# Re-timing of the phase-1 software pipeline: tail stages 1 and 2 one slot earlier, context transposes over two slots, ScalarE order of softmax and probability copies

A Trainium2 kernel in raw Bass, reviewed for correctness before it was run.

## The reference

~~~python
import numpy as np
import jax
import jax.numpy as jnp
def _softmax(x, axis=-1):
    return jax.nn.softmax(x, axis=axis)
def _gelu(x):
    return jax.nn.gelu(x, approximate=True)
def _silu(x):
    return jax.nn.silu(x)
def _sigmoid(x):
    return jax.nn.sigmoid(x)
def _layernorm(x, axis=-1, eps=1e-05):
    m = jnp.mean(x, axis=axis, keepdims=True)
    v = jnp.var(x, axis=axis, keepdims=True)
    return (x - m) / jnp.sqrt(v + eps)
def _scatter_add(tgt, idx, src, axis=0):
    return tgt.at[idx].add(src)
def _segment_sum(src, seg, n):
    return jax.ops.segment_sum(src, seg, n)
kernel_name = 'mk_flamingo_gated_d2_seqx_r4_ef8174'
def setup_inputs(seed: int=0):
    np.random.seed(seed)
    _w = jnp.asarray
    def _rec_inputs():
        import jax
        import jax.numpy as jnp
        _rk = jax.random.key(seed)
        x = -0.0002928 + 1 * jax.random.normal(jax.random.fold_in(_rk, 1), (16, 112, 256), jnp.float32)
        _lenS = 112 - jax.random.randint(jax.random.fold_in(_rk, 7), (16,), 0, max(1, 112 // 4) + 1, jnp.int32)
        _lenS2 = 375 - jax.random.randint(jax.random.fold_in(_rk, 8), (16,), 0, max(1, 375 // 4) + 1, jnp.int32)
        _ctx_1024P = jax.random.normal(jax.random.fold_in(_rk, 11), (16, 16, 256), jnp.float32)
        _ctx_1024c = jax.random.dirichlet(jax.random.fold_in(_rk, 511), 0.3 * jnp.ones((16,), jnp.float32), (16, 375))
        _ctx_1024t = jnp.einsum('bsk,bkd->bsd', _ctx_1024c, _ctx_1024P)
        _ctx_1024t = _ctx_1024t * jax.lax.rsqrt(jnp.mean(jnp.square(_ctx_1024t)) + 1e-12) * 0.953939
        ctx_1024 = 4.13588e-05 + 0.999923 * (_ctx_1024t + 0.3 * jax.random.normal(jax.random.fold_in(_rk, 611), (16, 375, 256), jnp.float32))
        _g = jax.random.normal(jax.random.fold_in(_rk, 9001), (2, 2), jnp.float32)
        _g = jnp.sign(_g) * jnp.maximum(jnp.abs(_g), 1.0) + (_g == 0) * 1.0
        g_xattn = _g[0]
        g_ffn = _g[1]
        return (x, ctx_1024, g_xattn, g_ffn)
    x, ctx_1024, g_xattn, g_ffn = _rec_inputs()
    def _L0_xattn_setup():
        import jax, jax.numpy as jnp
        import numpy as np
        DIM = 256
        NUM_HEADS = 16
        DIM_HEAD = 64
        INNER = NUM_HEADS * DIM_HEAD
        SCALE = DIM_HEAD ** (-0.5)
        def _layernorm(x, gamma, beta, eps=1e-05):
            mu = jnp.mean(x, axis=-1, keepdims=True)
            var = jnp.mean(jnp.square(x - mu), axis=-1, keepdims=True)
            return (x - mu) * jax.lax.rsqrt(var + eps) * gamma + beta
        key = jax.random.key(seed)
        ks = jax.random.split(key, 8)
        B, SQ, SK = (2, 512, 1024)
        x = jax.random.normal(ks[0], (B, SQ, DIM), dtype=jnp.float32)
        context = jax.random.normal(ks[1], (B, SK, DIM), dtype=jnp.float32)
        ln_gamma = jnp.ones((DIM,), jnp.float32)
        ln_beta = jnp.zeros((DIM,), jnp.float32)
        w_q = jax.random.normal(ks[2], (DIM, INNER), dtype=jnp.float32) / np.sqrt(DIM)
        w_kv = jax.random.normal(ks[3], (DIM, 2 * INNER), dtype=jnp.float32) / np.sqrt(DIM)
        w_out = jax.random.normal(ks[4], (INNER, DIM), dtype=jnp.float32) / np.sqrt(INNER)
        b_out = jnp.zeros((DIM,), jnp.float32)
        gate = jnp.array([0.5], jnp.float32)
        return {'x': x, 'context': context, 'ln_gamma': ln_gamma, 'ln_beta': ln_beta, 'w_q': w_q, 'w_kv': w_kv, 'w_out': w_out, 'b_out': b_out, 'gate': gate}
    _L0_xattn_all = _L0_xattn_setup()
    _L0_xattn_in = {k: v for k, v in _L0_xattn_all.items() if k in ('ln_gamma', 'ln_beta', 'w_q', 'w_kv', 'w_out', 'b_out', 'gate')}
    del _L0_xattn_all
    def _L0_ffn_setup():
        import jax, jax.numpy as jnp
        import numpy as np
        B, N, D = (4, 512, 256)
        SPARSITY = 0.01
        key = jax.random.key(seed)
        k1, k2, k3 = jax.random.split(key, 3)
        x = jax.random.normal(k1, (B, N, D), dtype=jnp.float32)
        spatial = jax.random.normal(k2, (D, D), dtype=jnp.float32) * 0.02
        freq = jnp.fft.fft(spatial, axis=-1)
        k = int(D * SPARSITY)
        mag = jnp.abs(freq)
        kth = jax.lax.top_k(mag, k)[0][:, -1:]
        w_sparse = jnp.where(mag >= kth, freq, 0.0 + 0j)
        bias = jax.random.normal(k3, (D,), dtype=jnp.float32) * 0.01
        return {'x': x, 'w_freq_real': jnp.real(w_sparse).astype(jnp.float32), 'w_freq_imag': jnp.imag(w_sparse).astype(jnp.float32), 'bias': bias}
    _L0_ffn_all = _L0_ffn_setup()
    _L0_ffn_in = {k: v for k, v in _L0_ffn_all.items() if k in ('w_freq_real', 'w_freq_imag', 'bias')}
    del _L0_ffn_all
    def _L1_xattn_setup():
        import jax, jax.numpy as jnp
        import numpy as np
        B, S, D_IN, D_MODEL = (4, 512, 256, 256)
        key = jax.random.key(seed)
        ks = jax.random.split(key, 9)
        return {'q': jax.random.normal(ks[0], (B, S, D_IN), jnp.float32), 'k': jax.random.normal(ks[1], (B, S, D_IN), jnp.float32), 'v': jax.random.normal(ks[2], (B, S, D_IN), jnp.float32), 'Wq': jax.random.normal(ks[3], (D_IN, D_MODEL), jnp.float32) * 0.02, 'bq': jax.random.normal(ks[4], (D_MODEL,), jnp.float32) * 0.02, 'Wk': jax.random.normal(ks[5], (D_IN, D_MODEL), jnp.float32) * 0.02, 'bk': jax.random.normal(ks[6], (D_MODEL,), jnp.float32) * 0.02, 'Wv': jax.random.normal(ks[7], (D_IN, D_MODEL), jnp.float32) * 0.02, 'bv': jax.random.normal(ks[8], (D_MODEL,), jnp.float32) * 0.02}
    _L1_xattn_all = _L1_xattn_setup()
    _L1_xattn_in = {k: v for k, v in _L1_xattn_all.items() if k in ('Wq', 'bq', 'Wk', 'bk', 'Wv', 'bv')}
    del _L1_xattn_all
    def _L1_ffn_setup():
        import jax, jax.numpy as jnp
        import numpy as np
        ALPHA = 1.702
        LIMIT = 7.0
        EPS = 1e-05
        E = 16
        K = 4
        def _swiglu(h):
            x_glu = jnp.minimum(h[..., ::2], LIMIT)
            x_lin = jnp.clip(h[..., 1::2], LIMIT, LIMIT)
            return x_glu * jax.nn.sigmoid(ALPHA * x_glu) * (x_lin + 1.0)
        key = jax.random.key(seed)
        ks = jax.random.split(key, 7)
        B, T, H, I = (1, 512, 256, 256)
        x = jax.random.normal(ks[0], (B, T, H), jnp.float32)
        scale = jnp.ones((H,), jnp.float32)
        gate_w = jax.random.normal(ks[1], (E, H), jnp.float32) * 0.02
        gate_b = jnp.zeros((E,), jnp.float32)
        mlp1_w = jax.random.normal(ks[2], (E, 2 * I, H), jnp.float32) * 0.02
        mlp1_b = jax.random.normal(ks[3], (E, 2 * I), jnp.float32) * 0.02
        mlp2_w = jax.random.normal(ks[4], (E, H, I), jnp.float32) * 0.02
        mlp2_b = jax.random.normal(ks[5], (E, H), jnp.float32) * 0.02
        return dict(x=x, scale=scale, gate_w=gate_w, gate_b=gate_b, mlp1_w=mlp1_w, mlp1_b=mlp1_b, mlp2_w=mlp2_w, mlp2_b=mlp2_b)
    _L1_ffn_all = _L1_ffn_setup()
    _L1_ffn_in = {k: v for k, v in _L1_ffn_all.items() if k in ('scale', 'gate_w', 'gate_b', 'mlp1_w', 'mlp1_b', 'mlp2_w', 'mlp2_b')}
    del _L1_ffn_all
    return {'x': x, 'ctx_1024': ctx_1024, 'g_xattn': g_xattn, 'g_ffn': g_ffn, 'L0_xattn_ln_gamma': _L0_xattn_in['ln_gamma'], 'L0_xattn_ln_beta': _L0_xattn_in['ln_beta'], 'L0_xattn_w_q': _L0_xattn_in['w_q'], 'L0_xattn_w_kv': _L0_xattn_in['w_kv'], 'L0_xattn_w_out': _L0_xattn_in['w_out'], 'L0_xattn_b_out': _L0_xattn_in['b_out'], 'L0_xattn_gate': _L0_xattn_in['gate'], 'L0_ffn_w_freq_real': _L0_ffn_in['w_freq_real'], 'L0_ffn_w_freq_imag': _L0_ffn_in['w_freq_imag'], 'L0_ffn_bias': _L0_ffn_in['bias'], 'L1_xattn_Wq': _L1_xattn_in['Wq'], 'L1_xattn_bq': _L1_xattn_in['bq'], 'L1_xattn_Wk': _L1_xattn_in['Wk'], 'L1_xattn_bk': _L1_xattn_in['bk'], 'L1_xattn_Wv': _L1_xattn_in['Wv'], 'L1_xattn_bv': _L1_xattn_in['bv'], 'L1_ffn_scale': _L1_ffn_in['scale'], 'L1_ffn_gate_w': _L1_ffn_in['gate_w'], 'L1_ffn_gate_b': _L1_ffn_in['gate_b'], 'L1_ffn_mlp1_w': _L1_ffn_in['mlp1_w'], 'L1_ffn_mlp1_b': _L1_ffn_in['mlp1_b'], 'L1_ffn_mlp2_w': _L1_ffn_in['mlp2_w'], 'L1_ffn_mlp2_b': _L1_ffn_in['mlp2_b']}
def reference(x, ctx_1024, g_xattn, g_ffn, L0_xattn_ln_gamma, L0_xattn_ln_beta, L0_xattn_w_q, L0_xattn_w_kv, L0_xattn_w_out, L0_xattn_b_out, L0_xattn_gate, L0_ffn_w_freq_real, L0_ffn_w_freq_imag, L0_ffn_bias, L1_xattn_Wq, L1_xattn_bq, L1_xattn_Wk, L1_xattn_bk, L1_xattn_Wv, L1_xattn_bv, L1_ffn_scale, L1_ffn_gate_w, L1_ffn_gate_b, L1_ffn_mlp1_w, L1_ffn_mlp1_b, L1_ffn_mlp2_w, L1_ffn_mlp2_b):
    import jax
    import jax.numpy as jnp
    def _L0_xattn_ref(x, context, ln_gamma, ln_beta, w_q, w_kv, w_out, b_out, gate):
        import jax, jax.numpy as jnp
        import numpy as np
        DIM = 256
        NUM_HEADS = 16
        DIM_HEAD = 64
        INNER = NUM_HEADS * DIM_HEAD
        SCALE = DIM_HEAD ** (-0.5)
        def _layernorm(x, gamma, beta, eps=1e-05):
            mu = jnp.mean(x, axis=-1, keepdims=True)
            var = jnp.mean(jnp.square(x - mu), axis=-1, keepdims=True)
            return (x - mu) * jax.lax.rsqrt(var + eps) * gamma + beta
        B, SQ, _ = x.shape
        SK = context.shape[1]
        xn = _layernorm(x, ln_gamma, ln_beta)
        q = (xn @ w_q).reshape(B, SQ, NUM_HEADS, DIM_HEAD)
        kv = context @ w_kv
        k, v = jnp.split(kv, 2, axis=-1)
        k = k.reshape(B, SK, NUM_HEADS, DIM_HEAD)
        v = v.reshape(B, SK, NUM_HEADS, DIM_HEAD)
        scores = jnp.einsum('bqhd,bkhd->bhqk', q * SCALE, k)
        attn = jax.nn.softmax(scores, axis=-1)
        out = jnp.einsum('bhqk,bkhd->bqhd', attn, v).reshape(B, SQ, INNER)
        out = out @ w_out + b_out
        return out * jnp.tanh(gate[0])
    def _L0_ffn_ref(x, w_freq_real, w_freq_imag, bias):
        import jax, jax.numpy as jnp
        import numpy as np
        B, N, D = (4, 512, 256)
        SPARSITY = 0.01
        w = jax.lax.complex(w_freq_real, w_freq_imag)
        x_freq = jnp.fft.fft(x, axis=-1)
        y_freq = jnp.einsum('bnd,do->bno', x_freq, w)
        y = jnp.real(jnp.fft.ifft(y_freq, axis=-1))
        return y + bias
    def _L1_xattn_ref(q, k, v, Wq, bq, Wk, bk, Wv, bv):
        import jax, jax.numpy as jnp
        import numpy as np
        B, S, D_IN, D_MODEL = (4, 512, 256, 256)
        qp = jnp.einsum('bsd,de->bse', q, Wq) + bq
        kp = jnp.einsum('bsd,de->bse', k, Wk) + bk
        vp = jnp.einsum('bsd,de->bse', v, Wv) + bv
        scale = 1.0 / jnp.sqrt(jnp.asarray(kp.shape[-1], jnp.float32))
        logits = jnp.einsum('bqe,bke->bqk', qp, kp) * scale
        attn = jax.nn.softmax(logits, axis=-1)
        return jnp.einsum('bqk,bke->bqe', attn, vp)
    def _L1_ffn_ref(x, scale, gate_w, gate_b, mlp1_w, mlp1_b, mlp2_w, mlp2_b):
        import jax, jax.numpy as jnp
        import numpy as np
        ALPHA = 1.702
        LIMIT = 7.0
        EPS = 1e-05
        E = 16
        K = 4
        def _swiglu(h):
            x_glu = jnp.minimum(h[..., ::2], LIMIT)
            x_lin = jnp.clip(h[..., 1::2], LIMIT, LIMIT)
            return x_glu * jax.nn.sigmoid(ALPHA * x_glu) * (x_lin + 1.0)
        t = x * jax.lax.rsqrt(jnp.mean(x * x, axis=-1, keepdims=True) + EPS) * scale
        g = jnp.einsum('bth,eh->bte', t, gate_w) + gate_b
        vals, idx = jax.lax.top_k(g, K)
        w = jax.nn.softmax(vals, axis=-1)
        route = jnp.sum(jax.nn.one_hot(idx, E, dtype=t.dtype) * w[..., None], axis=-2)
        route_e = jnp.moveaxis(route, -1, 0)
        def step(acc, p):
            w1, b1, w2, b2, r = p
            h = jnp.einsum('bth,ih->bti', t, w1) + b1
            s = _swiglu(h)
            y = jnp.einsum('bti,hi->bth', s, w2) + b2
            return (acc + r[..., None] * y, None)
        acc, _ = jax.lax.scan(step, jnp.zeros_like(x), (mlp1_w, mlp1_b, mlp2_w, mlp2_b, route_e))
        return x + acc
    x = x + jnp.tanh(g_xattn[0]) * _L0_xattn_ref(_layernorm(x, axis=-1), ctx_1024, L0_xattn_ln_gamma, L0_xattn_ln_beta, L0_xattn_w_q, L0_xattn_w_kv, L0_xattn_w_out, L0_xattn_b_out, L0_xattn_gate)
    x = x + jnp.tanh(g_ffn[0]) * _L0_ffn_ref(_layernorm(x, axis=-1), L0_ffn_w_freq_real, L0_ffn_w_freq_imag, L0_ffn_bias)
    x = x + jnp.tanh(g_xattn[1]) * _L1_xattn_ref(_layernorm(x, axis=-1), ctx_1024, ctx_1024, L1_xattn_Wq, L1_xattn_bq, L1_xattn_Wk, L1_xattn_bk, L1_xattn_Wv, L1_xattn_bv)
    x = x + jnp.tanh(g_ffn[1]) * _L1_ffn_ref(_layernorm(x, axis=-1), L1_ffn_scale, L1_ffn_gate_w, L1_ffn_gate_b, L1_ffn_mlp1_w, L1_ffn_mlp1_b, L1_ffn_mlp2_w, L1_ffn_mlp2_b)
    return x
_drawn_inputs = setup_inputs
def setup_inputs(seed=0):
    import zlib
    import numpy as np
    out = dict(_drawn_inputs(seed))
    spreads = {'g_ffn': (-1.0, 0.2),
     'L0_xattn_ln_gamma': (1.0, 0.2),
     'L0_xattn_ln_beta': (0.0, 0.1),
     'L0_xattn_b_out': (0.0, 0.1),
     'L1_ffn_scale': (1.0, 0.2),
     'L1_ffn_gate_b': (0.0, 0.1)}
    factors = {'L1_xattn_bq': 25.011, 'L1_xattn_bk': 64.0, 'L1_ffn_mlp2_b': 2.745}
    for name, (base, spread) in spreads.items():
        noise = np.random.default_rng([zlib.crc32(name.encode()), seed]).standard_normal(out[name].shape)
        drawn = base * np.exp(spread * noise) if base else spread * noise
        out[name] = jnp.asarray(drawn.astype(out[name].dtype))
    for name, factor in factors.items():
        out[name] = (out[name] * factor).astype(out[name].dtype)
    return out
~~~

## The kernel before

This version passed the check below.

Parts that the change does not touch are left out, as marked.

~~~python
from contextlib import ExitStack
import numpy as np
import concourse.bass as bass
from concourse import mybir
F32 = mybir.dt.float32
F32R = mybir.dt.float32r
ALU = mybir.AluOpType
ACT = mybir.ActivationFunctionType
AX = mybir.AxisListType
B, TQ, D = 16, 112, 256
SK = 375
KT = D // 128
NH, DH = 16, 64
NP = NH // 2
INNER = NH * DH
KEYT, NKEY = 125, 3
SKE = SK + 1
NE, TOPK = 16, 4
HID = 256
CB = 4
NC = B // CB
CT = CB * TQ
EPS = 1e-5
ALPHA, LIMIT = 1.702, 7.0
# ... lines 25 to 37 left out
class Step:
    def __init__(self, reg, off, par, heads=True, tail=True, load=True):
        self.reg, self.off, self.par = reg, off, par
        self.heads, self.tail, self.load = heads, tail, load
    def before(self):
        return Step(self.reg, self.off - 1, 1 - self.par)
    def after(self):
        return Step(self.reg, self.off + 1, 1 - self.par)
    def index(self):
        return self.off if self.reg is None else self.reg + self.off
def pipeline(eng, body, n):
# ... lines 49 to 64 left out
def build(nc, x, ctx, g_xattn, g_ffn, ln_gamma, ln_beta, w_q, w_kv, w_out, b_out, gate, w_re, w_im,
# ... lines 66 to 68 left out
    with top:
        def sb(name, shape, dt=F32, scope=top):
            return scope.enter_context(nc.sbuf_tensor(name, shape, dt))
        def sem(name):
            return top.enter_context(nc.semaphore(name))
# ... lines 74 to 80 left out
        psum = [top.enter_context(nc.psum_tensor(f"bank{i}", [128, 512], F32)) for i in range(8)]
# ... lines 82 to 85 left out
def phase1(nc, sb, event, sem, psum, ident, acc, tT_hi, tT_lo, route, x, ctx, g_xattn, g_ffn,
# ... lines 87 to 89 left out
    with scope:
# ... lines 91 to 103 left out
        GAMMA, BETA, BQ, BK, RMS = range(5)
# ... lines 105 to 152 left out
        KV = [psum[0], psum[1]]
        S = [psum[2], psum[3]]
        PT = [psum[4], psum[5]]
        OT = psum[6]
        TL = psum[7]
# ... lines 158 to 174 left out
        e_xn = event("e_xn", 1)
        e_s = event("e_s", NH)
        e_max = event("e_max", NH)
        e_exp = event("e_exp", NH)
        e_rinv = event("e_rinv", NH)
        e_prob = event("e_prob", NH)
        e_pt_pe = event("e_pt_pe", NH)
        e_pt = event("e_pt", NH)
        e_o = event("e_o", NH)
        e_oT = event("e_oT", NP)
        e_xb0 = event("e_xb0", 1)
        e_ch = event("e_ch", 11)
        e_tl = event("e_tl", 14)
        e_tl_act = event("e_tl_act", 7)
        e_tl_dve = event("e_tl_dve", 9)
        e_mv_t = event("e_mv_t", 4)
# ... lines 191 to 205 left out
        PASSES = ((0, 0), (0, 1), (1, 0))
        ctxT = (ctxT_hi, ctxT_lo)
        wkv = (wkv_hi, wkv_lo)
        kk = (k_hi, k_lo)
        qq = (q_hi, q_lo)
        qk = (qk_hi, qk_lo)
        USES = ["x"] * KT + ["q"] + ["c"] * KT + ["k"] * 2 + ["q"] + ["v0", "v1"] * NKEY + ["k"] * (NP - 2)
        ACT_READS = [int(u != "v1") for u in USES]
        DVE_READS = [int(u not in ("v0", "x")) for u in USES]
        USE_X, USE_C, USE_V = USES.index("x"), USES.index("c"), USES.index("v0")
        USE_Q = [n for n, u in enumerate(USES) if u == "q"]
        USE_K = [n for n, u in enumerate(USES) if u == "k"]
        def wait_kv_free(eng, step, n):
            last, shift = (n - 2, 0) if n >= 2 else (n - 2 + len(USES), -1)
            if ACT_READS[last]:
                e_kv_act.wait(eng, step, sum(ACT_READS[:last + 1]), shift)
            if DVE_READS[last]:
                e_kv_dve.wait(eng, step, sum(DVE_READS[:last + 1]), shift)
        TL_READ = {0: (0, 1), 1: (1, 1), 2: (1, 2), 3: (2, 2), 4: (3, 2), 5: (4, 3), 6: (5, 4),
                   7: (6, 4), 8: (6, 5), 9: (6, 6), 10: (7, 6), 11: (7, 7), 12: (7, 8), 13: (7, 9)}
        SLOT = {1: 0, 2: 1, 3: 3, 4: 4, 5: 5, 6: 6, 7: 8, 8: 9, 9: 10, 10: 13, 11: 14, 12: 16, 13: 17}
        STAGE = {s: n for n, s in SLOT.items()}
        SLOTS = NH + 3
        AT_STATS, AT_XN, AT_X, AT_CTX, AT_K, AT_Q = (7, 8), 9, 11, 13, (14, 15), (12, 16)
        LAG_T, LAG_O = 2, 3
        stage = v[:, :, :].rearrange("p a n -> p (a n)").rearrange("p (s n) -> p s n", n=D)
        gw_in = cmp_a[0:NE, :, :].rearrange("p a b -> p (a b)")
        dft_ab = [ctx_in[:, 1, 0:KT, :],
                  prob[:, :, :].rearrange("p a n -> p (a n)")[:, 0:KT * D].rearrange("p (k n) -> p k n", k=KT)]
        ST_WK, ST_RE, ST_IM, ST_COS, ST_SIN, ST_NSIN = 0, 2, 4, 6, 8, 10
        block = scope.enter_context(nc.Block())
        @block.sync
        def _(eng):
            def load(dst, src, s):
                eng.dma_start(dst, src).then_inc(s, 16)
            def wide(a):
                return a.rearrange("(k p) n -> p k n", p=128)
            load(acc[:, :, :].rearrange("p b d -> p (b d)").rearrange("p (k n) -> p k n", k=KT),
                 wide(w_kv), ld_wkv)
            load(stage[:, ST_WK:ST_WK + KT, :], wide(Wk1), ld_stage)
            load(stage[:, ST_RE:ST_RE + KT, :], wide(w_re), ld_stage)
            load(stage[:, ST_IM:ST_IM + KT, :], wide(w_im), ld_stage)
# ... lines 248 to 255 left out
        N_STAGE, N_W, N_VEC = 7, 5, 12
        @block.gpsimd
        def _(eng):
# ... lines 259 to 263 left out
            def load_ctx(b, par):
                eng.dma_start(ctx_in[0:KEYT, par, :, :],
                              ctx[bass.ds(b, 1), :, :].rearrange("b (k t) d -> t (b k) d", t=KEYT)
                              ).then_inc(e_ctx.handle, 16)
            for n, value in enumerate((-0.5, EPS, 1.5)):
                eng.memset(consts[:, n:n + 1], value)
            eng.memset(ident[:, :], 0.0).then_inc(s_ident, 1)
            eng.memset(earlier[:, :, :], 1.0).then_inc(s_zero, 1)
            eng.wait_ge(s_ident, 1)
            eng.affine_select(out=ident[:, :], in_=ident[:, :], compare_op=ALU.not_equal, fill=1.0,
                              base=0, pattern=[[-1, 128]], channel_multiplier=1).then_inc(s_ident, 1)
            eng.wait_ge(s_zero, 1)
# ... lines 276 to 312 left out
            def body(st):
# ... lines 314 to 323 left out
                for s in range(SLOTS):
                    if s == SLOT[8] + 1 and st.load:
                        if st.tail:
                            e_tl.wait(eng, tb, 9)
                        else:
                            e_s.wait(eng, st, s)
                        load_ctx(st.after().index(), 1 - st.par)
                    if st.tail:
                        if s == SLOT[2]:
                            e_mv_t.wait(eng, tb, 2)
                            power(lt[8], lt[9], e_rs_t)
                            e_xb.done(eng.tensor_tensor(xb2[:, :], x2[:, :], rows[0:TQ, 2, :], ALU.add))
                        if s == SLOT[9]:
                            e_mv_t.wait(eng, tb, 3)
                            power(lt[8], lt[9], e_rs_t)
                        if s == SLOT[9] + 1:
                            e_mv_t.wait(eng, tb, 4)
                            power(lt[20], lt[21], e_rs_t)
# ... lines 342 to 346 left out
                            e_xb.done(eng.tensor_tensor(xm[:, :], xm[:, :], x3[:, :], ALU.add))
                        if s == SLOT[10]:
                            at = bass.ds(tb.index() * TQ, TQ)
                            e_tl_act.wait(eng, tb, TL_READ[10][0])
                            pt(eng.tensor_copy(tT_hi[:, :, at], tf[:, :, :]))
                            pt.wait(tb)
                            e_tT.done(eng.tensor_tensor(tT_lo[:, :, at], tf[:, :, :],
                                                        tT_hi[:, :, at].bitcast(F32), ALU.subtract))
                        if s == SLOT[12]:
                            e_route.wait(eng, tb, 1)
                            e_route_c.done(eng.tensor_copy(
                                route[:, :, bass.ds(tb.index(), 1)].rearrange("t e b -> t (e b)"),
                                rk[:, 2, :]))
                    if st.load:
# ... lines 361 to 364 left out
            pipeline(eng, body, B)
        @block.scalar
        def _(eng):
            eng.wait_ge(ld_vec, 16 * N_VEC)
            eng.activation(gt[:, 0:5], gates[:, :], ACT.Tanh).then_inc(s_gates, 1)
            eng.wait_ge(ld_wkv, 16)
            eng.activation(wkv_hi[:, :, :].rearrange("p k n -> p (k n)"),
                           acc[:, :, :].rearrange("p b d -> p (b d)"), ACT.Copy).then_inc(s_wkv, 1)
            eng.wait_ge(s_rows, 1)
            eng.wait_ge(s_zero, 2)
            def read_kv(step, n):
                assert ACT_READS[n]
                e_kv_pe.wait(eng, step, n + 1)
                return KV[n % 2]
            def key_hi(step, p):
                bank = read_kv(step, USE_K[p])
                e_kv_act.done(eng.activation(k_hi[:, p, :], bank[:, 0:SKE], ACT.Copy))
            def ahead(nx, s):
                if s == AT_CTX:
                    for k in range(KT):
                        bank = read_kv(nx, USE_C + k)
                        e_kv_act.done(eng.activation(ctxT_hi[:, nx.par, k, 0:SK], bank[:, 0:SK],
                                                     ACT.Copy))
                if s == AT_X:
                    for k in range(KT):
                        bank = read_kv(nx, USE_X + k)
                        e_kv_act.done(eng.activation(xnT[:, k, :], bank[:, 0:TQ], ACT.Identity,
                                                     bias=cols[:, BETA, k:k + 1],
                                                     scale=cols[:, GAMMA, k:k + 1]))
                if s in AT_K:
                    key_hi(nx, AT_K.index(s))
                if s in AT_Q:
                    n = AT_Q.index(s)
                    bank = read_kv(nx, USE_Q[n])
                    pairs = slice(n * NP // 2, (n + 1) * NP // 2)
                    for half in range(2):
                        rows_ = slice(64 * half, 64 * half + 64)
                        last = eng.activation(
                            q_hi[rows_, pairs, half, :],
                            bank[rows_, 0:NP // 2 * TQ].rearrange("p (a t) -> p a t", t=TQ),
                            ACT.Copy, scale=scale_h)
                    e_kv_act.done(last)
            def body(st):
                tb = st.before()
                if st.heads:
                    for j in range(NKEY):
                        bank = read_kv(st, USE_V + 2 * j)
                        e_kv_act.done(eng.activation(v[0:KEYT, j, 0:512], bank[0:KEYT, :], ACT.Copy))
                for s in range(SLOTS + 1):
                    if s >= 1:
                        read(st, s - 1)
                    if st.heads and s < NH:
                        e_max.wait(eng, st, s + 1)
                        e_pt_pe.wait(eng, st, s - 1)
                        e_exp.done(eng.activation(prob[0:TQ, s % 2, :], S[s % 2][0:TQ, 0:SK], ACT.Exp,
                                                  bias=negmax[:, s:s + 1], accum_out=rowsum[:, s:s + 1]))
                    if st.heads and LAG_T <= s < NH + LAG_T:
                        h = s - LAG_T
                        e_pt_pe.wait(eng, st, h + 1)
                        e_o.wait(eng, st, h - 1)
                        e_pt.done(eng.activation(probT[:, h % 2, :, :].rearrange("p k t -> p (k t)"),
                                                 PT[h % 2][0:KEYT, 0:NKEY * TQ], ACT.Copy))
                    if st.tail:
                        if s == SLOT[6] + 1:
                            e_bias1.wait(eng, tb, 1)
                            e_tl_act.done(eng.activation(prob1[:, :], TL[0:TQ, 0:SK], ACT.Exp,
                                                         bias=sm1[:, 3:4], accum_out=sm1[:, 4:5]))
                        if s == SLOT[11] + 1:
                            e_gmax.wait(eng, tb, 1)
                            e_gexp.done(eng.activation(rk[:, 1, :], gl[:, :], ACT.Exp, bias=rs[:, 0:1]))
            def read(st, s):
                tb = st.before()
                if st.heads and s % 2 == 0 and s // 2 + 2 < NP:
                    key_hi(st, s // 2 + 2)
                if st.tail:
                    if s in (SLOT[1], SLOT[3]):
                        e_tl.wait(eng, tb, STAGE[s] + 1)
                        e_tl_act.done(eng.activation(nT[:, :, :].rearrange("p k t -> p (k t)"),
                                                     TL[:, 0:KT * TQ], ACT.Copy))
                    if s == SLOT[4]:
                        e_tl.wait(eng, tb, 5)
                        for k in range(KT):
                            last = eng.activation(q1T[:, k, :], TL[:, k * TQ:(k + 1) * TQ],
                                                  ACT.Identity, bias=cols[:, BQ, k:k + 1],
                                                  scale=scale_1)
                        e_tl_act.done(last)
                    if s == SLOT[5]:
                        e_tl.wait(eng, tb, 6)
                        e_tl_act.done(eng.activation(qk_hi[:, :, :].rearrange("p k t -> p (k t)"),
                                                     TL[:, 0:KT * TQ], ACT.Copy))
                    if s == SLOT[7]:
                        e_tl.wait(eng, tb, 8)
                        e_tl_act.done(eng.activation(prob1T[:, :, :].rearrange("p k t -> p (k t)"),
                                                     TL[0:KEYT, 0:NKEY * TQ], ACT.Copy))
                    if s == SLOT[10]:
                        e_tl.wait(eng, tb, 11)
                        e_tT.wait(eng, tb, 1, -1)
                        for k in range(KT):
                            last = eng.activation(tf[:, k, :], TL[:, k * TQ:(k + 1) * TQ],
                                                  ACT.Copy, scale=cols[:, RMS, k:k + 1])
                        e_tl_act.done(last)
                if st.load:
                    ahead(st.after(), s)
# ... lines 468 to 471 left out
        def _(eng):
# ... lines 473 to 479 left out
            eng.tensor_tensor(wkv_lo[:, :, :].rearrange("p k n -> p (k n)"),
                              acc[:, :, :].rearrange("p b d -> p (b d)"),
                              wkv_hi[:, :, :].bitcast(F32).rearrange("p k n -> p (k n)"),
                              ALU.subtract).then_inc(s_wkv_lo, 1)
            eng.wait_ge(s_su_pe, 1)
            eng.tensor_copy(wk1T[:, :, :].rearrange("p k n -> p (k n)"), KV[0][:, :])
            eng.tensor_copy(gwT[:, :, :].rearrange("p k n -> p (k n)"), KV[1][:, 0:KT * NE]
                            ).then_inc(s_su, 1)
            for n in range(2):
# ... lines 489 to 494 left out
            eng.wait_ge(s_zero, 2)
            def read_kv(step, n):
                assert DVE_READS[n]
                e_kv_pe.wait(eng, step, n + 1)
                if ACT_READS[n]:
                    e_kv_act.wait(eng, step, sum(ACT_READS[:n + 1]))
                return KV[n % 2]
            def key_lo(step, p):
                bank = read_kv(step, USE_K[p])
                e_kv_dve.done(eng.tensor_tensor(k_lo[:, p, :], bank[:, 0:SKE],
                                                k_hi[:, p, :].bitcast(F32), ALU.subtract))
            def value(step, j):
                bank = read_kv(step, USE_V + 2 * j + 1)
                e_kv_dve.done(eng.tensor_copy(v[0:KEYT, j, 512:1024], bank[0:KEYT, :]))
            def stats(chain, step, src, at, e_done, squares=False):
                chain(eng.bn_stats(at[:, 0:6], src))
# ... lines 511 to 529 left out
            def norm(dst, src, at):
                return eng.tensor_scalar(dst, src, at[:, 6:7], at[:, 9:10], ALU.subtract, ALU.mult)
            lh = [ln_h[:, 0:12], ln_h[:, 12:24]]
            lt = [ln_t[:, 0:12], ln_t[:, 12:24]]
            def ahead(nx, s, ch):
                if s == AT_STATS[0]:
                    e_x.wait(eng, nx, 1)
                    stats(ch, nx, x_in[:, nx.par, :], lh[0], e_mv_h)
                if s == AT_STATS[1]:
                    e_rs_h.wait(eng, nx, 1)
                    refine(ch, nx, lh[0])
                    ch(norm(n0[:, :], x_in[:, nx.par, :], lh[0]))
                    ch.wait(nx)
                    stats(ch, nx, n0[:, :], lh[1], e_mv_h)
                if s == AT_XN:
                    e_rs_h.wait(eng, nx, 2)
                    refine(ch, nx, lh[1])
                    e_xn.done(norm(xn[:, :], n0[:, :], lh[1]))
                if s == AT_CTX:
                    for k in range(KT):
                        bank = read_kv(nx, USE_C + k)
                        e_kv_dve.done(eng.tensor_tensor(ctxT_lo[:, nx.par, k, 0:SK], bank[:, 0:SK],
                                                        ctxT_hi[:, nx.par, k, 0:SK].bitcast(F32),
                                                        ALU.subtract))
                if s in AT_K:
                    key_lo(nx, AT_K.index(s))
                if s in AT_Q:
                    n = AT_Q.index(s)
                    bank = read_kv(nx, USE_Q[n])
                    pairs = slice(n * NP // 2, (n + 1) * NP // 2)
                    for half in range(2):
                        rows_ = slice(64 * half, 64 * half + 64)
                        last = eng.scalar_tensor_tensor(
                            q_lo[rows_, pairs, half, :],
                            bank[rows_, 0:NP // 2 * TQ].rearrange("p (a t) -> p a t", t=TQ),
                            scale_h, q_hi[rows_, pairs, half, :].bitcast(F32),
                            ALU.mult, ALU.subtract)
                    e_kv_dve.done(last)
            def body(st):
                tb = st.before()
                ch, ct = Chain(eng, e_ch), Chain(eng, e_ct)
                if st.heads:
                    value(st, 0)
                if st.tail:
                    e_tl.wait(eng, tb, 1)
                    e_xb0.wait(eng, tb, 1)
                    e_xb.wait(eng, tb, 3, -1)
                    e_tl_dve.done(eng.scalar_tensor_tensor(x1[:, :], TL[0:TQ, 0:D], gt[0:TQ, 5:6],
                                                           xb0[:, tb.par, :], ALU.mult, ALU.add))
                    e_tl_dve.wait(eng, tb, 1)
                    stats(ct, tb, x1[:, :], lt[0], e_mv_t)
                if st.heads:
                    value(st, 1)
                if st.tail:
                    e_rs_t.wait(eng, tb, 1)
                    refine(ct, tb, lt[0])
                    e_n.done(norm(n1[:, :], x1[:, :], lt[0]))
                if st.heads:
                    value(st, 2)
                for s in range(SLOTS + 1):
                    if st.heads:
                        if s > LAG_O + 1 and (s - LAG_O) % 2 == 0:
                            p = (s - LAG_O) // 2 - 1
                            e_o.wait(eng, st, 2 * p + 2)
                            e_oT.done(eng.tensor_copy(oT[:, p, :], OT[:, 0:TQ]))
                        if 1 <= s <= NH:
                            e_exp.wait(eng, st, s)
                            e_rinv.done(eng.reciprocal(rinv[:, s - 1:s], rowsum[:, s - 1:s]))
                        if s < NH:
                            e_s.wait(eng, st, s + 1)
                            e_max.done(eng.tensor_reduce(negmax[:, s:s + 1], S[s % 2][0:TQ, 0:SK], AX.X,
                                                         ALU.max, negate=True))
                        if 1 <= s <= NH:
                            e_rinv.wait(eng, st, s)
                            e_prob.done(eng.tensor_scalar(prob[0:TQ, (s - 1) % 2, :],
# ... lines 605 to 613 left out
                assert ch.n in (0, e_ch.per) and ct.n in (0, e_ct.per), (ch.n, ct.n)
            def tail(tb, s, ct):
                if s == SLOT[2]:
                    e_tl.wait(eng, tb, 3)
                    e_xb.wait(eng, tb, 1)
                    e_tl_dve.done(eng.scalar_tensor_tensor(x2[:, :], TL[0:TQ, 0:D], gt[0:TQ, 2:3],
# ... lines 620 to 626 left out
                if s == SLOT[5]:
                    e_tl.wait(eng, tb, 6)
                    e_tl_act.wait(eng, tb, TL_READ[5][0])
                    eng.tensor_copy(sm1[:, 0:1], TL[0:TQ, 256:257])
                    e_tl_dve.done(eng.tensor_tensor(
                        qk_lo[:, :, :].rearrange("p k t -> p (k t)"), TL[:, 0:KT * TQ],
                        qk_hi[:, :, :].bitcast(F32).rearrange("p k t -> p (k t)"), ALU.subtract))
                if s == SLOT[6]:
                    e_tl.wait(eng, tb, 7)
                    e_tl_dve.done(eng.tensor_reduce(sm1[:, 1:2], TL[0:TQ, 0:SK], AX.X, ALU.max))
                    e_tl_dve.wait(eng, tb, TL_READ[6][1])
# ... lines 638 to 641 left out
                if s == SLOT[6] + 1:
                    e_tl_act.wait(eng, tb, TL_READ[6][0])
                    ct(eng.reciprocal(sm1[:, 5:6], sm1[:, 4:5]))
                    ct.wait(tb)
                    ct(eng.tensor_tensor(sm1[:, 6:7], sm1[:, 5:6], gt[0:TQ, 1:2], ALU.mult))
                if s == SLOT[8]:
                    e_tl.wait(eng, tb, 9)
                    e_tl_dve.done(eng.tensor_copy(cT[:, :, :].rearrange("p k t -> p (k t)"),
                                                  TL[:, 0:KT * TQ]))
                if s == SLOT[9]:
                    e_tl.wait(eng, tb, 10)
                    e_xb.wait(eng, tb, 2)
                    ct.wait(tb)
# ... lines 655 to 668 left out
                if s == SLOT[11]:
                    e_tl.wait(eng, tb, 12)
                    e_tl_dve.done(eng.tensor_tensor(gl[:, :], TL[0:TQ, 0:NE], gbrow[0:TQ, :],
                                                    ALU.add))
# ... lines 673 to 695 left out
                if s == SLOT[12]:
                    e_tl.wait(eng, tb, 13)
                    e_tl_dve.done(eng.tensor_copy(rT[:, :], TL[0:NE, 0:TQ]))
                if s == SLOT[13]:
                    e_tl.wait(eng, tb, 14)
                    e_xb.wait(eng, tb, 3)
                    e_tl_dve.done(eng.tensor_tensor(
# ... lines 703 to 709 left out
        def _(eng):
# ... lines 711 to 719 left out
            last.then_inc(s_su_pe, 1)
            def square(bank, terms):
                for m in range(KT):
                    n = 0
# ... lines 724 to 752 left out
            def key(step, p):
                n = USE_K[p]
                wait_kv_free(eng, step, n)
                e_kv_pe.done(split_product(
                    KV[n % 2][:, 0:SKE], lambda i, k: wkv[i][:, k, p * 128:(p + 1) * 128],
                    lambda j, k: ctxT[j][:, step.par, k, :]))
            def tail(tb, n):
                if n == 0:
                    e_oT.wait(eng, tb, NP)
                    e_tl_dve.wait(eng, tb, TL_READ[13][1], -1)
                else:
                    a, d = TL_READ[n - 1]
                    if n == 1 or TL_READ[n - 2][0] != a:
                        if a:
                            e_tl_act.wait(eng, tb, a)
                    if n == 1 or TL_READ[n - 2][1] != d:
                        e_tl_dve.wait(eng, tb, d)
# ... lines 770 to 773 left out
                if n in (1, 3, 10):
                    e_n.wait(eng, tb, {1: 1, 3: 2, 10: 3}[n])
                    src = {1: n1, 3: n2, 10: tn}[n]
                    for k in range(KT):
                        last = eng.transpose(TL[:, k * TQ:(k + 1) * TQ],
                                             src[:, k * 128:(k + 1) * 128], ident[0:TQ, 0:TQ])
                if n == 2:
                    for k in range(KT):
                        last = eng.matmul(TL[0:TQ, 0:D], nT[:, k, :], fmix[:, k, :], start=(k == 0),
                                          stop=(k == KT - 1))
                if n == 4:
                    for m in range(KT):
                        for k in range(KT):
                            last = eng.matmul(TL[:, m * TQ:(m + 1) * TQ],
                                              wq1[:, k, m * 128:(m + 1) * 128], nT[:, k, :],
                                              start=(k == 0), stop=(k == KT - 1))
                if n == 5:
                    for k in range(KT):
                        eng.matmul(TL[0:TQ, 256:257], q1T[:, k, :], cols[:, BK, k:k + 1],
                                   start=(k == 0), stop=(k == KT - 1))
                    for m in range(KT):
                        for k in range(KT):
                            last = eng.matmul(TL[:, m * TQ:(m + 1) * TQ],
                                              wk1T[:, k, m * 128:(m + 1) * 128], q1T[:, k, :],
                                              start=(k == 0), stop=(k == KT - 1))
                if n == 6:
                    last = split_product(TL[0:TQ, 0:SKE], lambda i, k: qk[i][:, k, :],
                                         lambda j, k: ctxT[j][:, tb.par, k, :])
                if n == 7:
                    for k in range(NKEY):
                        last = eng.transpose(TL[0:KEYT, k * TQ:(k + 1) * TQ],
                                             prob1[:, k * KEYT:(k + 1) * KEYT], ident[0:TQ, 0:TQ])
                if n == 8:
                    for m in range(KT):
                        for k in range(NKEY):
                            last = eng.matmul(TL[:, m * TQ:(m + 1) * TQ],
                                              ctx_in[0:KEYT, tb.par, k, m * 128:(m + 1) * 128],
                                              prob1T[:, k, :], start=(k == 0), stop=(k == NKEY - 1))
                if n == 9:
                    for k in range(KT):
                        last = eng.matmul(TL[0:TQ, 0:D], cT[:, k, :], wv1[:, k, :], start=(k == 0),
                                          stop=(k == KT - 1))
                if n == 11:
                    for k in range(KT):
                        last = eng.matmul(TL[0:TQ, 0:NE], tf[:, k, :], gwT[:, k, :], start=(k == 0),
                                          stop=(k == KT - 1))
                if n == 12:
                    e_route.wait(eng, tb, 1)
                    last = eng.transpose(TL[0:NE, 0:TQ], rk[:, 2, :], ident[0:TQ, 0:TQ])
                if n == 13:
                    last = eng.matmul(TL[0:TQ, 0:D], rT[:, :], b2[:, :], start=True, stop=True)
                e_tl.done(last)
            def ahead(nx, s):
                if s == AT_CTX:
                    e_ctx.wait(eng, nx, 1)
                    for k in range(KT):
                        wait_kv_free(eng, nx, USE_C + k)
                        for j in range(NKEY):
                            last = eng.transpose(KV[(USE_C + k) % 2][:, j * KEYT:(j + 1) * KEYT],
                                                 ctx_in[0:KEYT, nx.par, j, k * 128:(k + 1) * 128],
                                                 ident[0:KEYT, 0:KEYT])
                        e_kv_pe.done(last)
                if s == AT_X:
                    e_xn.wait(eng, nx, 1)
                    for k in range(KT):
                        wait_kv_free(eng, nx, USE_X + k)
                        e_kv_pe.done(eng.transpose(KV[(USE_X + k) % 2][:, 0:TQ], xn[:, k * 128:(k + 1) * 128],
                                                   ident[0:TQ, 0:TQ]))
                if s in AT_K:
                    if s == AT_K[0]:
                        e_kv_dve.wait(eng, nx, sum(DVE_READS[:USE_C + KT]))
                    key(nx, AT_K.index(s))
                if s in AT_Q:
                    n = AT_Q.index(s)
                    if n == 0:
                        e_kv_act.wait(eng, nx, sum(ACT_READS[:USE_X + KT]))
                    wait_kv_free(eng, nx, USE_Q[n])
                    for a in range(NP // 2):
                        p = n * NP // 2 + a
                        for k in range(KT):
                            last = eng.matmul(KV[USE_Q[n] % 2][:, a * TQ:(a + 1) * TQ],
                                              wq[:, k, p * 128:(p + 1) * 128], xnT[:, k, :],
                                              start=(k == 0), stop=(k == KT - 1))
                    e_kv_pe.done(last)
            def body(st):
                tb = st.before()
                for n in range(2 * NKEY):
                    j, half = n // 2, n % 2
                    if n == 2 and st.tail:
                        tail(tb, 0)
                    if not st.heads:
                        continue
                    wait_kv_free(eng, st, USE_V + n)
                    e_kv_pe.done(split_product(
                        KV[(USE_V + n) % 2][0:KEYT, :],
                        lambda i, k: ctxT[i][:, st.par, k, j * KEYT:(j + 1) * KEYT],
                        lambda jj, k: wkv[jj][:, k, INNER + half * 512:INNER + (half + 1) * 512]))
                for s in range(SLOTS):
                    if st.heads and s < NH:
                        p, half = s // 2, s % 2
                        if half == 0:
                            n = max(USE_Q[1], USE_K[p])
                            e_kv_dve.wait(eng, st, sum(DVE_READS[:n + 1]))
                        e_exp.wait(eng, st, *((s - 1, 0) if s >= 2 else (NH + s - 1, -1)))
                        for n, (i, j) in enumerate(PASSES):
                            last = eng.matmul(S[s % 2][0:TQ, 0:SKE], qq[i][:, p, half, :], kk[j][:, p, :],
                                              start=(n == 0), stop=(n == len(PASSES) - 1))
                        e_s.done(last)
                    if st.heads and LAG_T <= s < NH + LAG_T:
                        h = s - LAG_T
                        e_prob.wait(eng, st, h + 1)
                        e_pt.wait(eng, st, *((h - 1, 0) if h >= 2 else (NH + h - 1, -1)))
                        for k in range(NKEY):
                            last = eng.transpose(PT[h % 2][0:KEYT, k * TQ:(k + 1) * TQ],
                                                 prob[0:TQ, h % 2, k * KEYT:(k + 1) * KEYT],
                                                 ident[0:TQ, 0:TQ])
                        e_pt_pe.done(last)
                    if st.heads and LAG_O <= s < NH + LAG_O:
                        h = s - LAG_O
                        p, half = h // 2, h % 2
                        e_pt.wait(eng, st, h + 1)
                        if half == 0:
                            e_oT.wait(eng, st, p)
                        for k in range(NKEY):
                            last = eng.matmul(
                                OT[64 * half:64 * half + 64, 0:TQ],
                                v[0:KEYT, k, h * DH:(h + 1) * DH], probT[:, h % 2, k, :],
                                start=(k == 0), stop=(k == NKEY - 1))
                        e_o.done(last)
                    if st.heads and s % 2 == 0 and s // 2 + 2 < NP:
                        key(st, s // 2 + 2)
                    if st.load:
                        ahead(st.after(), s)
                    if st.tail and s in STAGE:
                        tail(tb, STAGE[s])
            for s in range(SLOTS):
                ahead(Step(None, 0, 0), s)
            pipeline(eng, body, B)
def phase2(nc, sb, event, sem, psum, ident, acc, tT_hi, tT_lo, route, mlp1_w, mlp1_b, mlp2_w, out):
    scope = ExitStack()
    with scope:
        def t(name, shape, dt=F32):
            return sb(name, shape, dt, scope)
        HT = HID // 128
# ... lines 918 to 933 left out
        H = [[psum[0], psum[1]], [psum[2], psum[3]]]
        Y = [psum[4], psum[5]]
        WB = [psum[6], psum[7]]
        PASSES = ((0, 0), (0, 1), (1, 0))
        NCH = NC * HT
# ... lines 939 to 1144 left out
_INS = ["x", "ctx_1024", "g_xattn", "g_ffn", "L0_xattn_ln_gamma", "L0_xattn_ln_beta", "L0_xattn_w_q",
# ... lines 1146 to 1149 left out
def kernel(**inputs):
# ... lines 1151 to 1154 left out
    def give(name, a):
        a = np.ascontiguousarray(a)
        arrays[name] = a
        args.append(nc.dram_tensor(name, a.shape, mybir.dt.from_np(a.dtype), kind="ExternalInput").ap())
# ... lines 1159 to 1163 left out
    out = nc.dram_tensor("out_0", (B, TQ, D), F32, kind="ExternalOutput").ap()
# ... lines 1165 to 1168 left out
~~~

## The change

The change shortens stalls in the three-batch software pipeline of phase 1. The first normalised-input transpose of the tail (stage 1) and its ScalarE copy move ahead of the slot loop, so that the frequency-mix matmul can run in slot 0. The two context transposes for the next batch are spread over slots 13 and 14, which pushes the first two key products and the second query product one slot later. On ScalarE, each slot now evacuates the transposed probabilities before the next head's exponential, matching the order in which their inputs become ready.

~~~diff
--- before.py
+++ after.py
@@ -222,12 +222,12 @@
             if DVE_READS[last]:
                 e_kv_dve.wait(eng, step, sum(DVE_READS[:last + 1]), shift)
         TL_READ = {0: (0, 1), 1: (1, 1), 2: (1, 2), 3: (2, 2), 4: (3, 2), 5: (4, 3), 6: (5, 4),
                    7: (6, 4), 8: (6, 5), 9: (6, 6), 10: (7, 6), 11: (7, 7), 12: (7, 8), 13: (7, 9)}
-        SLOT = {1: 0, 2: 1, 3: 3, 4: 4, 5: 5, 6: 6, 7: 8, 8: 9, 9: 10, 10: 13, 11: 14, 12: 16, 13: 17}
+        SLOT = {1: -1, 2: 0, 3: 3, 4: 4, 5: 5, 6: 6, 7: 8, 8: 9, 9: 10, 10: 13, 11: 14, 12: 16, 13: 17}
         STAGE = {s: n for n, s in SLOT.items()}
         SLOTS = NH + 3
-        AT_STATS, AT_XN, AT_X, AT_CTX, AT_K, AT_Q = (7, 8), 9, 11, 13, (14, 15), (12, 16)
+        AT_STATS, AT_XN, AT_X, AT_CTX, AT_K, AT_Q = (7, 8), 9, 11, (13, 14), (15, 16), (12, 17)
         LAG_T, LAG_O = 2, 3
         stage = v[:, :, :].rearrange("p a n -> p (a n)").rearrange("p (s n) -> p s n", n=D)
         gw_in = cmp_a[0:NE, :, :].rearrange("p a b -> p (a b)")
         dft_ab = [ctx_in[:, 1, 0:KT, :],
@@ -379,13 +379,13 @@
             def key_hi(step, p):
                 bank = read_kv(step, USE_K[p])
                 e_kv_act.done(eng.activation(k_hi[:, p, :], bank[:, 0:SKE], ACT.Copy))
             def ahead(nx, s):
-                if s == AT_CTX:
-                    for k in range(KT):
-                        bank = read_kv(nx, USE_C + k)
-                        e_kv_act.done(eng.activation(ctxT_hi[:, nx.par, k, 0:SK], bank[:, 0:SK],
-                                                     ACT.Copy))
+                if s in AT_CTX:
+                    k = AT_CTX.index(s)
+                    bank = read_kv(nx, USE_C + k)
+                    e_kv_act.done(eng.activation(ctxT_hi[:, nx.par, k, 0:SK], bank[:, 0:SK],
+                                                 ACT.Copy))
                 if s == AT_X:
                     for k in range(KT):
                         bank = read_kv(nx, USE_X + k)
                         e_kv_act.done(eng.activation(xnT[:, k, :], bank[:, 0:TQ], ACT.Identity,
@@ -409,39 +409,43 @@
                 if st.heads:
                     for j in range(NKEY):
                         bank = read_kv(st, USE_V + 2 * j)
                         e_kv_act.done(eng.activation(v[0:KEYT, j, 0:512], bank[0:KEYT, :], ACT.Copy))
+                if st.tail:
+                    normed(tb, 1)
                 for s in range(SLOTS + 1):
                     if s >= 1:
                         read(st, s - 1)
-                    if st.heads and s < NH:
-                        e_max.wait(eng, st, s + 1)
-                        e_pt_pe.wait(eng, st, s - 1)
-                        e_exp.done(eng.activation(prob[0:TQ, s % 2, :], S[s % 2][0:TQ, 0:SK], ACT.Exp,
-                                                  bias=negmax[:, s:s + 1], accum_out=rowsum[:, s:s + 1]))
                     if st.heads and LAG_T <= s < NH + LAG_T:
                         h = s - LAG_T
                         e_pt_pe.wait(eng, st, h + 1)
                         e_o.wait(eng, st, h - 1)
                         e_pt.done(eng.activation(probT[:, h % 2, :, :].rearrange("p k t -> p (k t)"),
                                                  PT[h % 2][0:KEYT, 0:NKEY * TQ], ACT.Copy))
+                    if st.heads and s < NH:
+                        e_max.wait(eng, st, s + 1)
+                        e_pt_pe.wait(eng, st, s - 1)
+                        e_exp.done(eng.activation(prob[0:TQ, s % 2, :], S[s % 2][0:TQ, 0:SK], ACT.Exp,
+                                                  bias=negmax[:, s:s + 1], accum_out=rowsum[:, s:s + 1]))
                     if st.tail:
                         if s == SLOT[6] + 1:
                             e_bias1.wait(eng, tb, 1)
                             e_tl_act.done(eng.activation(prob1[:, :], TL[0:TQ, 0:SK], ACT.Exp,
                                                          bias=sm1[:, 3:4], accum_out=sm1[:, 4:5]))
                         if s == SLOT[11] + 1:
                             e_gmax.wait(eng, tb, 1)
                             e_gexp.done(eng.activation(rk[:, 1, :], gl[:, :], ACT.Exp, bias=rs[:, 0:1]))
+            def normed(tb, n):
+                e_tl.wait(eng, tb, n + 1)
+                e_tl_act.done(eng.activation(nT[:, :, :].rearrange("p k t -> p (k t)"),
+                                             TL[:, 0:KT * TQ], ACT.Copy))
             def read(st, s):
                 tb = st.before()
                 if st.heads and s % 2 == 0 and s // 2 + 2 < NP:
                     key_hi(st, s // 2 + 2)
                 if st.tail:
-                    if s in (SLOT[1], SLOT[3]):
-                        e_tl.wait(eng, tb, STAGE[s] + 1)
-                        e_tl_act.done(eng.activation(nT[:, :, :].rearrange("p k t -> p (k t)"),
-                                                     TL[:, 0:KT * TQ], ACT.Copy))
+                    if s == SLOT[3]:
+                        normed(tb, 3)
                     if s == SLOT[4]:
                         e_tl.wait(eng, tb, 5)
                         for k in range(KT):
                             last = eng.activation(q1T[:, k, :], TL[:, k * TQ:(k + 1) * TQ],
@@ -544,14 +548,14 @@
                 if s == AT_XN:
                     e_rs_h.wait(eng, nx, 2)
                     refine(ch, nx, lh[1])
                     e_xn.done(norm(xn[:, :], n0[:, :], lh[1]))
-                if s == AT_CTX:
-                    for k in range(KT):
-                        bank = read_kv(nx, USE_C + k)
-                        e_kv_dve.done(eng.tensor_tensor(ctxT_lo[:, nx.par, k, 0:SK], bank[:, 0:SK],
-                                                        ctxT_hi[:, nx.par, k, 0:SK].bitcast(F32),
-                                                        ALU.subtract))
+                if s in AT_CTX:
+                    k = AT_CTX.index(s)
+                    bank = read_kv(nx, USE_C + k)
+                    e_kv_dve.done(eng.tensor_tensor(ctxT_lo[:, nx.par, k, 0:SK], bank[:, 0:SK],
+                                                    ctxT_hi[:, nx.par, k, 0:SK].bitcast(F32),
+                                                    ALU.subtract))
                 if s in AT_K:
                     key_lo(nx, AT_K.index(s))
                 if s in AT_Q:
                     n = AT_Q.index(s)
@@ -823,17 +827,18 @@
                 if n == 13:
                     last = eng.matmul(TL[0:TQ, 0:D], rT[:, :], b2[:, :], start=True, stop=True)
                 e_tl.done(last)
             def ahead(nx, s):
-                if s == AT_CTX:
-                    e_ctx.wait(eng, nx, 1)
-                    for k in range(KT):
-                        wait_kv_free(eng, nx, USE_C + k)
-                        for j in range(NKEY):
-                            last = eng.transpose(KV[(USE_C + k) % 2][:, j * KEYT:(j + 1) * KEYT],
-                                                 ctx_in[0:KEYT, nx.par, j, k * 128:(k + 1) * 128],
-                                                 ident[0:KEYT, 0:KEYT])
-                        e_kv_pe.done(last)
+                if s in AT_CTX:
+                    k = AT_CTX.index(s)
+                    if k == 0:
+                        e_ctx.wait(eng, nx, 1)
+                    wait_kv_free(eng, nx, USE_C + k)
+                    for j in range(NKEY):
+                        last = eng.transpose(KV[(USE_C + k) % 2][:, j * KEYT:(j + 1) * KEYT],
+                                             ctx_in[0:KEYT, nx.par, j, k * 128:(k + 1) * 128],
+                                             ident[0:KEYT, 0:KEYT])
+                    e_kv_pe.done(last)
                 if s == AT_X:
                     e_xn.wait(eng, nx, 1)
                     for k in range(KT):
                         wait_kv_free(eng, nx, USE_X + k)
@@ -867,8 +872,10 @@
                     e_kv_pe.done(split_product(
                         KV[(USE_V + n) % 2][0:KEYT, :],
                         lambda i, k: ctxT[i][:, st.par, k, j * KEYT:(j + 1) * KEYT],
                         lambda jj, k: wkv[jj][:, k, INNER + half * 512:INNER + (half + 1) * 512]))
+                if st.tail:
+                    tail(tb, 1)
                 for s in range(SLOTS):
                     if st.heads and s < NH:
                         p, half = s // 2, s % 2
                         if half == 0:
~~~

## The check

The check is the build for the chip, then a run in the instruction-level simulator with its race detector on. The run must end, and the outputs must be finite and agree with the reference within bounds. The ways it can end:

A. it passes
B. a data race: two accesses to the same memory (SBUF, PSUM or DRAM) that nothing orders, a PSUM bank conflict among them
C. a semaphore race: a wait that different increments can meet, or an increment or clear that is not ordered with a wait and can change what the wait sees
D. deadlock or hang: instructions wait on each other for ever, whether the build finds the cycle, the simulator stops, or the run times out
E. NaN or inf turns up in an output or on the way
F. wrong values: finite, but they differ from the reference by more than the check allows
G. a read of memory that was never written or still holds another tile's data, or an access out of bounds
H. the build refuses the kernel: no space, an operand or instruction that the hardware rules do not allow, or a check of the builder such as low-precision accumulation
I. the chip stops the program with an error

## The review, before the run

**KV banks (`KV[n % 2]`, counts taken from `USES`).** These counts hold only if PE, ACT and DVE all follow the order x x q c c k k q, v×6, k×6.
- The new slots are x 11, q 12, c 13 and 14, k 15 and 16, q 17, so the order is unchanged. The current batch's last key product is at `s = 10`, before slot 11.
- `SLOTS` is 19, so slot 17 is reached in the body and in the PE prologue `for s in range(SLOTS)`. ACT runs `read(st, s - 1)` up to 18.
- `wait_kv_free`: c0 (use 3) waits for use 1. c1 (use 4) waits for the ACT and DVE reads of q (use 2). k0 waits for c0, k1 for c1, and q1 (use 7) for k0. All those reads come from earlier slots.
- `if s == AT_K[0]: e_kv_dve.wait(...)` still covers both `ctxT_lo` halves. PE in slot 15 needs DVE's pass for slot 14. That pass needs score 15, which PE issues earlier in the same slot, so there is no cycle.

**Parity buffers.** `tb.par == nx.par`, so `ctxT[nx.par]` overwrites what stage 6 reads in slot 6. PE issues the new transposes in slots 13 and 14, and the writers wait on `e_kv_pe`. `ctx_in` is reloaded only after `e_tl` reaches 9. `e_ctx.wait` at `k == 0` covers both halves.

**q_hi and q_lo.** The rewrite of pairs 4–7 waits on the PE product of slot 17, after the last score in slot 15. `xnT` is rewritten only after the next batch's x transposes.

**SLOT[1] = -1.** `s in STAGE` never meets -1. PE calls `tail(tb, 1)` once before the loop, and ACT calls `normed(tb, 1)` once. That keeps 14 `e_tl` increments and 7 `e_tl_act` increments per batch, in stage order. Both calls sit under `st.tail` alone, so the drain step with `heads=False` runs them too, and the first step skips them on both engines.

**Deadlock around the hoist.** PE `tail(tb, 1)` waits for `e_tl_dve` 1 and `e_n` 1. DVE issues both before `value(st, 2)`, without needing any score. PE has already issued all six value products, and product n=5 needs only `value(st, 1)`. Before the hoist, DVE already needed `e_rs_t` 1 ahead of head 0, so no new dependence on Pool closes a cycle. ACT drains its three v0 reads before `normed`.

**TL bank.** Stage 0 is read by DVE (`e_tl_dve` 1), then stage 1 is written. ACT reads it after `e_tl` 2, and stage 2 in slot 0 waits for `e_tl_act` 1. DVE reads that after `e_tl` 3, and stage 3 waits for `e_tl_dve` 2. The bank never has two engines on it at once, which is what the Trainium skill's "PSUM — Partial Sum Buffer" page requires.

**nT.** The second write waits for `e_tl` 4, after the stage 2 matmuls that read the first contents.

**x2, n1, xb2 one slot earlier.** DVE reaches x2 only after `e_tl` 3, so `n1` has been consumed. The previous batch's x2 readers finished in the previous body. Pool's slot 0 waits for `e_mv_t` 2, and nothing in DVE's heads needs Pool before that.

**ACT reorder.** In slot s the copy of h = s-2 needs PE's transposes of slot s. Those need scores s (exp s-2) and `e_prob` s-1 (DVE iteration s-1, also exp s-2). Nothing before them needs exp(s). `e_pt_pe.wait(eng, st, s - 1)` still guards the overwrite of `prob`. The tail exponentials at `SLOT[6] + 1` and `SLOT[11] + 1` still come last in their slots. PE's consumer in slot 8 needs only ACT's slot 7, and `e_gexp` follows an `e_max` that DVE gives before its tail work.

**Shapes and numerics.** Operands and arithmetic are the same; only issue positions move. `normed` is defined before `pipeline` calls `body`.

**Least trusted place.** Omitted lines could use `AT_CTX` as an integer or test `SLOT[1]` inside a loop, in Pool's or DVE's tail. The visible `e_mv_t` 2 at `SLOT[2]` implies that statistic 1 is handled before Pool's loop. DVE's visible tail starts at `SLOT[2]`, so this looks closed.

A 89%, B 3%, C 1%, D 4%, E 0.5%, F 1%, G 0.5%, H 1%, I 0%.

Forecast: A

## The result

The version passed the check.

## Which parts matter

Each of these was run through the same check:

- the change without its part at lines 416 to 427 (from `if st.heads and s < NH:`) of the kernel before: passed the check
- the change without its part at lines 827 to 871 (from `if s == AT_CTX:`) of the kernel before: deadlocked ("DeadlockException: Deadlock detected! / simulate(): machine quiescent with 21 timeline(s) still parked — deadlock: /   core 0 I-113: parked on SemWait { wait: SyncWait { sync_type: semaphore, id: 118, ant_name: Some("e_mv_h"), wait_mode: sem_ge_imm, wait_value: Some(3), wait_reg: None }, receive_overhead_ns: 35 }")

## Why

The full change passes, so none of its moves breaks an ordering or a value that the check can see. The two partial runs narrow down which moves matter.

**PE's share is necessary.** One run left out the PE part that splits the context transposes and adds `tail(tb, 1)` before the slot loop. It deadlocked.
- `AT_CTX` is now the tuple `(13, 14)`, so the old test `if s == AT_CTX:` is never true on PE. PE then issues only x, x and q, and `e_kv_pe` stands at 3.
- In code order, PE's next act is in slot 15: `e_kv_dve.wait(eng, nx, sum(DVE_READS[:USE_C + KT]))`, which is a wait for 3. Only then does it issue the first key product, which would raise `e_kv_pe` to 4.
- DVE reads q, so `e_kv_dve` is 1. Its next KV read is the first context half, where `e_kv_pe.wait(eng, step, n + 1)` needs 4.
- PE therefore waits for two DVE reads, and DVE waits for a PE product that stands behind PE's own wait.

The printed timeline, parked on `e_mv_h` at 3, fits this. `AT_STATS` holds two statistics per batch, so the third would belong to the next batch. DVE never gets there. The message does not name the engine that waits, and it shows one of 21 timelines.

The same omission also removes the only issue of stage 1, because `s in STAGE` never equals -1. The stall above comes first, so this second gap was not run alone.

**KV order.** The slots x 11, q 12, c 13 and 14, k 15 and 16, q 17 follow `USES`. The current batch's last key product is at slot 10 and `SLOTS` is 19, so nothing overlaps or falls off the end. Swapping two of these slots on one engine only would make the cumulative counts name the wrong use (not run).

**The hoisted stage 1.** On PE, `tail(tb, 1)` follows all six value products. On ACT, `normed(tb, 1)` follows the three `v0` copies. Had ACT called `normed` before those copies, it would wait for `e_tl` 2 while PE, still in the value products, waited in `wait_kv_free` for a copy ACT had not made. That would be a cycle (not run). Both calls depend on `st.tail` alone, so the step without heads still issues all 14 stages.

**TL and nT.** Stage 2 waits for `e_tl_act` 1, and stage 3 waits for `e_tl_dve` 2, both from `TL_READ`. The second copy into `nT` waits for `e_tl` 4, which PE raises after the stage 2 matmuls.

**The order of ACT's copy and exponential is free here.** The run without the swap passed. The copy waits for `e_pt_pe` at `h + 1`, which is `s - 1`. The exponential waits for `e_pt_pe` at `s - 1` too. Neither needs the other's output in that slot, and the kernel passes the check in both orders.

What the evidence does not settle: the hidden lines of Pool and DVE that follow `SLOT[2] = 0`, and whether the change is faster. No timing is printed.

## On a chip

The speed gain that the re-timing aims at is also open, since nothing shown measures it.

## The review in hindsight

The forecast of A was right. Two steps decided it.

The first was walking `USES` against the new slots on all engines, with the use numbers for `wait_kv_free` and what PE's wait at `AT_K[0]` covers. The run without PE's part stalls, by the code, at the place where that agreement between engines is lost.

The second was the count for the hoist: "PE calls `tail(tb, 1)` once before the loop, and ACT calls `normed(tb, 1)` once", with the observation that -1 never matches `s in STAGE`, and the check that ACT drains its `v0` reads before `normed`.

The ACT reorder was traced to its inputs and found free of a cycle. The run without the swap agrees that correctness does not hang on it.

One small point: the review says `e_pt_pe.wait(eng, st, s - 1)` "still guards the overwrite of `prob`". That is true, but after the swap the copy just before it waits for the same count on the same engine, so from slot 2 on the guard repeats a wait already met. This does not affect the conclusion.

## What to carry to other kernels

When a slot constant becomes a tuple or moves outside a loop's range, find every test of it on every engine. A stale `s == AT_CTX` does not fail to build; it silently skips work, and the run here ended in a deadlock whose printed wait was on a different semaphore. For cumulative counts, list the shared use order and check that each engine still takes all of its own uses in that order. Before swapping two operations within one engine's slot, check that neither needs the other's result, directly or through another engine, and that neither overwrites what the other still reads; here the kernel passed in both orders.
